# A change to a kernel

A Trainium2 kernel in raw Bass. Each change is traced through the code before it is run; then its result is given, and at the end why.

## The inputs

From the reference program:

~~~python
kernel_name = 'mk_cond_seq_d4_seqx_r4_bf9d7d'
~~~

The reference program's inputs, by name, type and shape:

~~~text
x: float32 [4, 512, 288]
cond_1152: float32 [4, 288]
L0_cond_w_adaln: float32 [288, 1728]
L0_cond_b_adaln: float32 [1728]
L0_cond_w_qkv: float32 [288, 864]
L0_cond_b_qkv: float32 [864]
L0_cond_w_proj: float32 [288, 288]
L0_cond_b_proj: float32 [288]
L0_cond_w_gate: float32 [288, 4]
L0_cond_w1: float32 [4, 288, 1152]
L0_cond_b1: float32 [4, 1152]
L0_cond_w2: float32 [4, 1152, 288]
L0_cond_b2: float32 [4, 288]
L1_cond_qkv_w: float32 [288, 864]
L1_cond_qkv_b: float32 [864]
L1_cond_out_w: float32 [288, 288]
L1_cond_out_b: float32 [288]
L1_cond_w1: float32 [288, 1152]
L1_cond_b1: float32 [1152]
L1_cond_w2: float32 [1152, 288]
L1_cond_b2: float32 [288]
L1_cond_ada_w: float32 [288, 1728]
L1_cond_ada_b: float32 [1728]
L2_cond_W_qkv: float32 [288, 864]
L2_cond_b_qkv: float32 [864]
L2_cond_W_proj: float32 [288, 288]
L2_cond_b_proj: float32 [288]
L2_cond_W_fc1: float32 [288, 1152]
L2_cond_b_fc1: float32 [1152]
L2_cond_W_fc2: float32 [1152, 288]
L2_cond_b_fc2: float32 [288]
L2_cond_W_ada: float32 [288, 1728]
L2_cond_b_ada: float32 [1728]
L3_cond_P: float32 [288, 64]
L3_cond_W: float32 [2016, 288]
L3_cond_b: float32 [2016]
~~~

## The kernel

This version passes the check below. Parts that the changes do not touch are left out, as marked.

~~~python
import concourse.bass as bass
from concourse import mybir
from contextlib import ExitStack
F32 = mybir.dt.float32
F32R = mybir.dt.float32r
U32 = mybir.dt.uint32
BF16 = mybir.dt.bfloat16
I32 = mybir.dt.int32
ALU = mybir.AluOpType
ACT = mybir.ActivationFunctionType
AX = mybir.AxisListType
ADD = bass.bass_isa.ReduceOp.add
B, N, C = 4, 512, 288
TOK = B * N
HEADS, HD = 16, 18
HID = 4 * C
EXPERTS = 4
LAYERS = 3
P = 128
TT = N // P
NT = TOK // P
KC = C // P
TAIL = C - KC * P
T3 = 3 * TAIL
TB = T3 + 2
HG = HEADS // 4
# ... lines 27 to 35 stand in the diff
LN_EPS = 1e-6
SCALE = float(HD) ** -0.5
# ... lines 38 to 63 left out
PARTS = 5
# ... lines 65 to 69 left out
PROJ_SLOTS = ((2, 6), (2, 7), (3, 0), (3, 1))
def build(nc, x, cond, layers, l3_P, l3_W, l3_b, out):
    ctx = ExitStack()
    with ctx:
        BASE = (nc.sbuf_base + 31) // 32 * 32
        top = [BASE]
        def at(name, shape, dt, offset):
            return nc.alloc_sbuf_tensor_at(name, shape, dt, offset=offset)
        def new(name, shape, dt):
            size = 2 if dt == BF16 else 4
            for n in shape[1:]:
                size *= n
            t = at(name, shape, dt, top[0])
            top[0] += (size + 31) // 32 * 32
            return t
# ... lines 85 to 89 left out
        XS = at("x_split", [P, B, 2, KC, N], F32R, xo)
# ... lines 91 to 104 stand in the diff
        L3J = at("l3_junk", [VP, C], F32, ra + 23040)
        UT0, UT1 = ra, ra + 22528
# ... lines 107 to 117 left out
        ET = at("e_t", [D3, C], F32, UT0 + 3200)
# ... lines 119 to 131 stand in the diff
        W2H = at("w2_hi", [P, HM, C], F32R, rb + 23040)
        W2L = at("w2_lo", [P, HM, C], F32R, rb + 33408)
        OH0 = at("o_hi0", [P, KC, N], F32R, rb + 40960)
        OL0 = at("o_lo0", [P, KC, N], F32R, rb + 45056)
# ... lines 136 to 157 left out
        WPH = new("wproj_hi", [P, KC, C], F32R)
        WPL = new("wproj_lo", [P, KC, C], F32R)
        WPT = new("wproj_tail", [TB, C], F32R)
# ... lines 161 to 193 left out
        CNT = small("chunks_ahead", [2, 4, EXPERTS])
# ... lines 195 to 205 left out
        MODC = new("mod_cols", [P, LAYERS, KC + 1, 4, B], F32)
        MV = new("ln_stats", [P, NT, 2], F32)
        BN6 = new("bn6", [P, TT, 6], F32)
        RST = new("rstd", [P, NT], F32)
# ... lines 210 to 218 stand in the diff
        WGR = new("wgate_raw", [P, KC + 1, EXPERTS], F32)
# ... lines 220 to 235 left out
        QC = new("qr_cols", [D3, 12], F32)
# ... lines 237 to 244 left out
        ZT = at("z_t", [D3, N], F32, ra + 22528)
        assert top[0] <= nc.sbuf_usable_end, (top[0], nc.sbuf_usable_end)
# ... lines 247 to 254 stand in the diff
        XTD = nc.dram_tensor("moe_rows_d", [TOK, C], F32, kind="Internal").ap()
        SLD = nc.dram_tensor("slot_tokens_d", [MOE_ROWS, 1], I32, kind="Internal").ap()
        YD = nc.dram_tensor("moe_out_d", [SLOT_ROWS, C], F32, kind="Internal").ap()
        def sem(name):
            return ctx.enter_context(nc.semaphore(name))
# ... lines 260 to 282 left out
        s_lo = sem("x_lo_made")
# ... lines 284 to 291 stand in the diff
        s_one = sem("ones_stored")
        s_or = sem("ones_row_loaded")
        s_ld = [sem(f"stacks_loaded{g}") for g in range(HG)]
        s_s = sem("scores_for_max")
# ... lines 296 to 302 stand in the diff
        s_ot = sem("o_t_copied")
# ... lines 304 to 379 left out
        s_zc = sem("last_z_copied")
# ... lines 381 to 387 stand in the diff
                return b if s == 0 else B + b
# ... lines 389 to 421 left out
        def qk_bank(l, b, m):
            return (0, 1, 3 if l == 2 and b == 0 else 7)[(QN * b + m) % 3]
# ... lines 424 to 432 stand in the diff
            return 16 * (4 + 8 * l)
# ... lines 434 to 437 left out
        def steps_beside(j):
            late = {0: 0, 1: 0, 2: 1, 3: 2, 4: 3, 5: 4, 6: 4, 7: 5}
            res = []
            for b in range(1, B):
                for k in range(O_STEPS):
                    at_ = HM * b - O_STEPS + k
                    if b == 1:
                        at_ = late.get(k, at_)
                    if at_ == j:
# ... lines 447 to 453 stand in the diff
            return [f for f, (a, _) in enumerate(SETS) if a == l]
        def steps_of(l):
            return UNITS * len(sets_of(l))
        def tile_pieces(j):
            t, m = divmod(j, HM)
            first, second = ((4, 6, 8), (5, 7)) if t == 0 else ((2, 5, 8), (4, 7))
# ... lines 460 to 501 left out
        def split_terms(H, L, T, XHi, XLo, XTa, wc, xc, tail):
            terms = []
            for c in range(KC):
                terms += [(H[:, c, wc], XHi[:, c, xc]), (L[:, c, wc], XHi[:, c, xc]), (H[:, c, wc], XLo[:, c, xc])]
            return terms + [(T[0:tail, wc], XTa[0:tail, xc])]
# ... lines 507 to 518 stand in the diff
        block = ctx.enter_context(nc.Block())
        @block.sync
        def _(sp):
            x_v = x.rearrange("b (t p) c -> b p t c", p=P)
            def load_k288(dst, w, bias, s):
                sp.dma_start(dst[:, 0:KC, :], w[0:KC * P, :].rearrange("(k p) n -> p k n", p=P)).then_inc(s, 16)
                for r in range(3):
                    sp.dma_start(dst[r * TAIL:(r + 1) * TAIL, KC, :], w[KC * P:C, :]).then_inc(s, 16)
                for r in range(2):
                    sp.dma_start(dst[T3 + r:T3 + r + 1, KC, :], bias.unsqueeze(0)).then_inc(s, 16)
            def load_ada(l, h):
                cols, s = slice(3 * C * h, 3 * C * (h + 1)), (s_ra, s_rb)[h]
                dst = ada(l)[h]
                sp.dma_start(dst[0:96, :, :], layers[l]["ada_w"][:, cols].rearrange("(k p) n -> p k n", p=96)).then_inc(s, 16)
# ... lines 533 to 559 left out
            def load_mods(l):
                sp.wait_ge(s_gd, mods_stored(l))
                with nc.allow_non_contiguous_dma("columns of the modulation"):
                    for h in range(2):
                        src = GD[l][3 * h:3 * h + 2]
                        dst = MODC[:, l, :, 2 * h:2 * h + 2, :].rearrange("p c v b -> p c (v b)")
# ... lines 566 to 680 left out
            with nc.allow_non_contiguous_dma("narrow gate weight"):
                sp.dma_start(WGR[:, 0:KC, :], wg[0:KC * P, :].rearrange("(k p) n -> p k n", p=P)).then_inc(s_wg, 16)
# ... lines 683 to 689 stand in the diff
                    sp.dma_start(SCD[:, 96 * k:96 * k + 96].rearrange("b p -> p b"), SC[0:96, k, :]).then_inc(s_scd, 16)
            for l in range(LAYERS):
# ... lines 692 to 723 stand in the diff
                    if l >= 1 and b == 0:
                        sp.wait_ge(*((s_cb, 2 * B) if l == 1 else (s_xr, NT * (sets_of(l - 1)[-1] + 1))))
                        load_gate(l, 1)
                    if l == 0 and b == 0:
# ... lines 728 to 743 stand in the diff
                f0 = first_set(l)
                def ffn_loads():
                    if l + 1 < LAYERS:
                        store_gates(l + 1)
                        sp.wait_ge(s_mod, l + 2)
                    else:
                        sp.wait_ge(s_wl, split_no["p", l] + 1)
                    load_w1(f0)
# ... lines 752 to 770 stand in the diff
                    load_mods(l + 1)
# ... lines 772 to 790 left out
        def _(gp):
# ... lines 792 to 805 left out
            half, mhalf, mone, nrm, sg, t_, w0, w_, rd = (QC[:, i:i + 1] for i in range(9))
# ... lines 807 to 812 left out
            def reflector(k):
                n, col = C - k, slice(k, k + 1)
# ... lines 815 to 841 left out
                step(gp.tensor_scalar(w_, w0, rd, QMN[:, col], ALU.mult, ALU.mult))
                settle()
                step(gp.tensor_tensor(QM1[:, 0, 0:C - k], pivot, w_.to_broadcast([D3, C - k]), ALU.mult))
# ... lines 845 to 854 stand in the diff
# ... lines 855 to 864 left out
# ... lines 865 to 871 stand in the diff
# ... lines 872 to 877 left out
            def scale_of_rows(b):
# ... lines 879 to 882 left out
                gp.tensor_tensor(RST[:, tiles], RST[:, tiles], MHF[:, :].to_broadcast([P, TT]), ALU.pow).then_inc(s_rs, 1)
# ... lines 884 to 895 left out
            def gather_rows(t):
# ... lines 897 to 904 left out
                for q in range(quarters(t)):
                    gp.indirect_dma_start(out=XROW[t % 2][:, q, 0:C], out_offset=None, in_=XTD[:, :],
                                          in_offset=bass.IndirectOffsetOnAxis(ap=TIX[t % 2][:, q:q + 1], axis=0)).then_inc(m_x[t % 2], 16)
            def gather(k, b):
# ... lines 909 to 915 left out
# ... lines 916 to 924 stand in the diff
# ... lines 925 to 948 left out
# ... lines 949 to 957 stand in the diff
        def _(act):
            def mod_row(g):
                if g == 0:
                    act.wait_ge(s_m0, 2)
                    act.activation(GATES[0:B, 0, :], psum[0:B, 4, 0:C], ACT.Copy).then_inc(s_gr, 1)
                    return
                act.wait_ge(s_mod, 1)
                for q in (0, 2):
                    rows = slice(32 * q, 32 * q + B)
                    act.activation(GATES[rows, 1, :], psum[rows, 4, 0:C], ACT.Copy).then_inc(s_gr, 1)
# ... lines 968 to 984 left out
            def split_hi_first(l, kind, i):
                f, (a, z) = first_set(l), FIRST_TILES[kind][i]
                if kind == "1":
                    cols = slice(P * a, P * z)
# ... lines 989 to 998 left out
            def split_hi_tile(kind, t, i):
                if kind == "1m":
                    act.wait_ge(m_ra[i], 96 * t)
                    cols = slice(3 * P * i, 3 * P * (i + 1))
# ... lines 1003 to 1113 left out
            def turned(l, s, b, chunks=range(KC + 1)):
                n = tn(l, s, b)
                for c in chunks:
# ... lines 1117 to 1120 left out
                    src = psum[0:rows, chunk_bank(n, c), :]
                    if s == 1:
                        act.wait_ge(s_pj, o_parts_free(l, b))
                        H, _, T = o_parts(l, b)
                        dst = H[:, c, :] if c < KC else T[0:T3, :]
                        act.activation(dst, src, ACT.Copy).then_inc(s_hi, 1)
                        continue
                    act.activation(FX[0:rows, c, :], src, ACT.Identity,
                                   bias=MODC[0:rows, l, c, s, b:b + 1], scale=MODC[0:rows, l, c, s + 1, b:b + 1]).then_inc(s_fx, 1)
# ... lines 1130 to 1139 stand in the diff
                for t in range(TT):
                    act.activation(y[:, t, :], y[:, t, :], ACT.Identity, scale=LG[:, TT * b + t, k:k + 1]).then_inc(s_yw, 1)
            def qk_parts(l, b):
                for m in range(QN):
# ... lines 1144 to 1152 left out
                    if m == QN - 1 and b < B - 1:
                        values(l, b, (0, 1))
                    act.wait_ge(s_qk, i + 1)
# ... lines 1156 to 1165 stand in the diff
                    values(l, b, (2, 3))
# ... lines 1167 to 1171 left out
            def values(l, b, tiles):
# ... lines 1173 to 1194 stand in the diff
                if l == 0:
# ... lines 1196 to 1211 left out
                else:
                    qk_parts(l, 0)
                    qk_parts(l, 1)
                qk_parts(l, 2)
# ... lines 1216 to 1227 stand in the diff
                f0, J = first_set(l), steps_of(l)
                split_hi_first(l, "1", 0)
                turned(l, 2, 0, (0, 1))
                o_t(l, B * HG - 1)
                split_hi_first(l, "1", 1)
                act.activation(SCT[:, 0, :], SCT[:, 1, :], ACT.Gelu_apprx_tanh)
                for j in range(J):
# ... lines 1235 to 1239 left out
                    act.activation(HF[:, i % 2, :], bk(i % 2), ACT.Gelu_apprx_tanh).then_inc(s_g, 1)
# ... lines 1241 to 1278 left out
        def _(pe):
            def products(dst, terms, stop=True):
                for n, (a, r) in enumerate(terms):
                    i = pe.matmul(dst, a, r, start=(n == 0), stop=(n == len(terms) - 1))
                return i
# ... lines 1284 to 1333 left out
            def qkv(l, b, beside=None):
                pe.wait_ge(s_lo, tn(l, 0, b) + 1)
                for m in range(QN):
# ... lines 1337 to 1349 left out
                    cols = slice(P * m, P * m + chunk(m))
                    products(psum[0:chunk(m), qk_bank(l, b, m), :], split_terms(WQH, WQL, WQT, XS[:, b, 0], XS[:, b, 1], XT[:, N * b:N * b + N],
                                                                             cols, slice(0, N), TB)).then_inc(s_qk, 1)
# ... lines 1353 to 1358 left out
                for t in range(TT):
                    i = NT * l + TT * b + t
# ... lines 1361 to 1368 stand in the diff
                if u < 0:
                    return
                if u == 0:
                    pe.wait_ge(s_fx, 3 * tn(l, 1, 0))
                    pe.wait_ge(s_ld[0], LOAD * (B * l + 1))
# ... lines 1374 to 1435 stand in the diff
                if t == 0:
                    pe.wait_ge(s_ot, 16 * l + 4 * (b + 1))
                if b == 1 and t == 0:
                    pe.wait_ge(s_e, 256 * (l + 1))
# ... lines 1440 to 1448 left out
            def proj(l, b, t):
# ... lines 1450 to 1457 left out
                terms = split_terms(WPH, WPL, WPT, *parts, slice(0, C), slice(P * t, P * t + P), TB)
# ... lines 1459 to 1709 left out
            def u_step(n):
# ... lines 1711 to 1733 left out
                else:
                    for c in range(KC + 1):
                        rows = P if c < KC else TAIL
                        dst = psum[0:rows, 3, B * D3 * c:B * D3 * (c + 1)] if c < KC else psum[0:rows, 2, 0:B * D3]
# ... lines 1738 to 1767 left out
            for l in range(LAYERS):
# ... lines 1769 to 1791 left out
# ... lines 1792 to 1811 stand in the diff
# ... lines 1812 to 1842 left out
        def _(dve):
            steps = [0]
            def link(i):
                i.then_inc(s_dv, 1)
                steps[0] += 1
                dve.wait_ge(s_dv, steps[0])
# ... lines 1849 to 1859 left out
            def mod_cols(l):
                dve.wait_ge(s_ml, 160 * l)
# ... lines 1862 to 1870 stand in the diff
                        L, rows = WQT[:, :], slice(2 * TAIL, T3 + 1)
                    dve.tensor_tensor(qkv_cols(L[rows], w, True), qkv_cols(raw[rows], w, False),
                                      qkv_cols(H[rows], w, True).bitcast(F32), ALU.subtract).then_inc(s_wl, 1)
            def split_lo(key, raw, H, L, T):
                n = split_no[key]
                dve.wait_ge(s_wsp, n + 1)
                if T is None:
                    dve.tensor_tensor(L[:, :, :], raw, H[:, :, :].bitcast(F32), ALU.subtract).then_inc(s_wl, 1)
                    return
                dve.tensor_tensor(L[:, :, :], raw[:, 0:KC, :], H[:, :, :].bitcast(F32), ALU.subtract)
                dve.tensor_tensor(T[2 * TAIL:T3 + 1, :], raw[2 * TAIL:T3 + 1, KC, :], T[2 * TAIL:T3 + 1, :].bitcast(F32), ALU.subtract).then_inc(s_wl, 1)
# ... lines 1882 to 1910 left out
            def low(l, s, b):
                n = tn(l, s, b)
                dve.wait_ge(s_hi, 3 * n + 2)
                H, L, T, cols = XS[:, b, 0], XS[:, b, 1], XT, slice(N * b, N * b + N)
# ... lines 1915 to 1917 left out
            def low_o(l, b, chunks):
                n = tn(l, 1, b)
                H, L, T = o_parts(l, b)
# ... lines 1921 to 1924 left out
                for c in chunks:
# ... lines 1926 to 1928 left out
                    else:
                        rows = slice(TAIL, 2 * TAIL)
                        i = dve.tensor_tensor(T[rows, :], psum[rows, chunk_bank(n, c), :], T[rows, :].bitcast(F32), ALU.subtract)
                    i.then_inc(s_fx, 1)
# ... lines 1933 to 1984 stand in the diff
                dve.wait_ge(s_to, i + count)
# ... lines 1986 to 1989 left out
                src = psum[:, bank:bank + count, :].rearrange("p t (h d) -> p t h d", d=32)
# ... lines 1991 to 1993 left out
                dve.tensor_tensor(rows, src[:, :, :, 0:HD], rc.unsqueeze(3).to_broadcast([P, count, HEADS, HD]), ALU.mult).then_inc(s_on, count)
# ... lines 1995 to 1997 left out
            def turned_o(l):
                n = tn(l, 1, 0)
                def hi(c):
                    rows = P if c < KC else T3
                    dve.wait_ge(s_tr, 3 * n + c + 1)
                    dst = OH0[:, c, :] if c < KC else OX0[0:T3, :]
# ... lines 2004 to 2009 left out
            def attn_add(l, b, tiles):
# ... lines 2011 to 2014 left out
                bank = proj_bank(l, b, tiles[0])
# ... lines 2016 to 2021 left out
            def first_to_ffn(l):
                o_rows(l, 0, (0, 1, 2, 3))
                turned_o(l)
                for tiles in ((0, 1), (2, 3)):
                    attn_add(l, 0, tiles)
                    stats(0, l, 2, tiles)
                if l == 0:
                    for t in range(TT):
                        i = dve.tensor_scalar(XMR[0][:, t, :], XR[:, t, :], MV[:, t, 0:1], RST[:, t:t + 1], ALU.subtract, ALU.mult)
                    i.then_inc(s_xm, 1)
                else:
                    normalise(l, 2, 0)
# ... lines 2034 to 2392 left out
            def expm_step(n):
# ... lines 2394 to 2428 left out
                else:
# ... lines 2430 to 2432 left out
                    if n == EXPM_STEPS - 1:
                        link(i)
                        for h in range(2):
                            half = slice(D3 * h, D3 * h + D3)
                            i = dve.tensor_tensor(ROT[:, 2 * h:2 * h + 2, :], RR[half, 0, :, :], ID8[half, 0:2, :], ALU.subtract)
                i.then_inc(s_pv, 1)
            def u_step(n):
# ... lines 2440 to 2462 left out
                elif n == 16:
                    i = dve.tensor_tensor(UTT[:, :], ET[:, :], psum[0:D3, 3, 0:C], ALU.subtract)
                else:
# ... lines 2466 to 2472 stand in the diff
            link(i)
# ... lines 2474 to 2480 stand in the diff
            dve.wait_ge(s_sce, 1)
# ... lines 2482 to 2493 left out
            for l in range(LAYERS):
# ... lines 2495 to 2536 left out
                else:
# ... lines 2538 to 2542 left out
                    ffn_take(sets_of(l - 1)[-1], B - 1)
# ... lines 2544 to 2559 stand in the diff
                f0, J = first_set(l), steps_of(l)
# ... lines 2561 to 2629 left out
~~~

## The check

Each version is built for the chip and then run in the instruction-level simulator with its race detector on. The run must end, and the outputs must be finite and agree with the reference within bounds. A version can fail by a data race, a semaphore race, a deadlock, NaN or inf, wrong values, a read of memory that it has not written, or a refusal by the build. The simulator fills memory that was never written with NaN and refuses most reads of bytes that still belong to an earlier tile. The race detector takes semaphore waits and drains, with what follows from them, as order. Queue order serves between TensorE's matmuls and transposes, except in the row-tile case below; on another engine it does not order a compute instruction's write after an earlier compute instruction's read, whatever the distance. It also counts as data races, when nothing orders them, two engines on one PSUM bank and 32-partition quadrant, reads included; two matmuls from different row tiles of one tiling mode into one bank and quadrant; and two Pool instructions in which different Q7 cores both read or both write the same 16 partitions, the cores being counted from each operand's start partition. A wait on an engine's compute instruction covers its earlier compute instructions. Most reads of SBUF or PSUM bytes last written under another tensor's name are refused, padding included.

## Change 1, to the kernel above

~~~diff
--- before.py
+++ after.py
@@ -27,9 +27,10 @@
 QKC = 2 * C
 QN = (QKC + P - 1) // P
 HM = HID // P
-STK = 6 * HD
+STK = 3 * HD
+VW = HD + 1
 MODW = 3 * C // 2
-PART_RUNS = [(0, 0, 3), (3, 1, 2), (5, 2, 1)]
+HALF = P // 2
 XNW = KC * P + T3
 SETS = [(1, 0), (2, 0)]
 UNITS = B * HM
@@ -91,14 +92,13 @@
         OT = at("o_t", [P, B * HG, N], F32, xo)
         XT = new("x_tail", [TB, TOK], F32R)
         ra = region(32768)
-        Q6 = at("q_stack", [STK + 1, HG, 4, N], BF16, ra)
-        K6 = at("k_stack", [STK + 1, HG, 4, N], BF16, ra + 16384)
+        Q6 = at("q_stack", [HALF + STK + 1, HG, 2, N], F32R, ra)
+        K6 = at("k_stack", [HALF + STK + 1, HG, 2, N], F32R, ra + 16384)
         XN = [at("x_norm0", [P, TT, XNW], F32, ra), at("x_norm1", [P, TT, XNW], F32, ra + 9728)]
         OH_ = at("o_hi", [P, KC, N], F32R, ra + 5632)
         FX = at("x_mod", [P, KC + 1, N], F32, ra + 16384)
         OL = at("o_lo", [P, KC, N], F32R, ra + 22528)
         OX = at("o_tail", [TB, N], F32R, ra + 26624)
-        QR = at("qk_r", [P, 2, N], F32, ra + 28672)
         HF = at("hid_f", [P, 2, N], F32, ra + 28672)
         L3W = at("l3_w", [VP, VT_, C], F32, ra)
         SCB = at("silu_c_all", [P, B, C], F32, ra + 18432)
@@ -119,13 +119,10 @@
         GG = at("u_rot", [P, KC + 1, B * D3], F32, UT0 + 4352)
         rb = region(59392)
         PE_ = at("probs", [P, TT, 4, N], F32, rb)
-        VST = at("v_stage", [P, HG, TT, 4, 32], F32, rb + 32768)
-        V = at("v", [P, NT, C], F32, rb + 40960)
         WQH = at("wqkv_hi", [P, KC, HID], F32R, rb)
         WQL = at("wqkv_lo", [P, KC, HID], F32R, rb + 13824)
         WQT = at("wqkv_tail", [TB, HID], F32R, rb + 9216)
-        PT = [at("qk_parts", [P, 3, 3, N], BF16, rb + 23040), at("qk_parts_more", [P, 2, 3, N], BF16, ra + 22528),
-              at("qk_parts_late", [P, 2, 3, N], BF16, ra + 9728)]
+        PT = at("qk_parts", [P, QN, 2, N], F32R, rb + 32768)
         W1H = at("w1_hi", [P, KC, HID], F32R, rb)
         W1L = at("w1_lo", [P, KC, HID], F32R, rb + 13824)
         W1T = at("w1_tail", [TB, HID], F32R, rb + 9216)
@@ -210,9 +207,9 @@
         RSH = new("minus_half_var", [P, TT], F32)
         RSQ = new("rstd_square", [P, TT], F32)
         RC = new("recip", [P, TT, HEADS], F32)
-        MX = new("minus_max", [P, 2, 32], BF16)
-        MXT = new("minus_max_t", [P, 2, 32], BF16)
-        ONE = new("ones_bf", [16, HG, P], BF16)
+        MX = new("minus_max", [P, 2, 32], F32R)
+        MXT = new("minus_max_t", [P, 2, 32], F32)
+        ONE = new("ones", [P, 32], F32)
         SC = new("silu_c", [97, 3, B], F32)
         SCT = new("silu_tmp", [96, 2, 3 * B], F32)
         IDN = new("ident", [P, P], F32)
@@ -247,8 +244,8 @@
         psum = ctx.enter_context(nc.psum_tensor("psum", [P, 8, 512], F32))
         def bk(i):
             return psum[:, i, :]
-        QKD = [nc.dram_tensor(f"qk_parts_d{l}", [3, B, QKC, N], BF16, kind="Internal").ap() for l in range(LAYERS)]
-        ONED = nc.dram_tensor("ones_d", [HG, 16, P], BF16, kind="Internal").ap()
+        QKD = [nc.dram_tensor(f"qk_parts_d{l}", [2, B, QKC, N], F32, kind="Internal").ap() for l in range(LAYERS)]
+        ONED = nc.dram_tensor("ones_d", [1, HG * 2 * N], F32, kind="Internal").ap()
         GD = [nc.dram_tensor(f"mods_d{l}", [6, B, C], F32, kind="Internal").ap() for l in range(LAYERS)]
         VD = nc.dram_tensor("skew_d", [B, SKEW], F32, kind="Internal").ap()
         SCD = nc.dram_tensor("silu_d", [B, C], F32, kind="Internal").ap()
@@ -284,8 +281,6 @@
         s_qk = sem("qk_products")
         s_p1 = sem("qk_part0")
         s_r1 = sem("qk_rest")
-        s_p2 = sem("qk_part1")
-        s_p3 = sem("qk_part2")
         s_pd = [sem(f"qk_parts_stored{i}") for i in range(PARTS)]
         s_vm = sem("v_products")
         s_v = sem("v_copied")
@@ -296,7 +291,6 @@
         s_mx = sem("row_max_made")
         s_mc = sem("row_max_turned")
         s_mr = [sem(f"row_max_placed{g}") for g in range(2)]
-        s_vs = sem("v_staged")
         s_st = sem("scores_t")
         s_e = sem("probs_made")
         s_av = sem("probs_used")
@@ -381,7 +375,7 @@
         s_zo = sem("last_products")
         s_fin = sem("last_added")
         s_out = sem("stored")
-        LOAD = 16 * 2 * len(PART_RUNS)
+        LOAD = 16 * 8
         MLP_COLS = 16 * (KC + 1)
         def tn(l, s, b):
             if l == 0:
@@ -424,9 +418,13 @@
         def chunk(m):
             return min(P, QKC - P * m)
         def part(i):
-            b, m = i // QN % B, i % QN
-            where = PT[0][:, m] if m < 3 else PT[1 if b < 2 else 2][:, m - 3]
-            return where[0:chunk(m)]
+            return PT[0:chunk(i % QN), i % QN]
+        def half(hf, n):
+            return slice(HALF * hf, HALF * hf + n)
+        def values_of(b, t):
+            return OT[:, HG * b:HG * b + HG, P * t:P * t + P].rearrange("p g (h d) -> p g h d", d=32)
+        def head(v):
+            return v % 2, v // 2 % 2
         def parts_in(l, b):
             return 16 * (B * l + b + 1)
         def mods_stored(l):
@@ -447,7 +445,7 @@
                         res.append((b, k))
             return res
         def score_bank(v):
-            return (4, 5, 7)[v % 3] if v < 15 else 5
+            return (4, 5, 7)[v % 3]
         def first_set(l):
             return l - 1
         def sets_of(l):
@@ -507,12 +505,12 @@
         def ada(l):
             return [ADA0, ADA[1]] if l == 0 else ADA
         QKV_CHUNKS = [(RAWQ[:, c, :], WQH[:, c, :]) for c in range(KC)] + [(RAWQ[0:TB, KC, :], WQT[:, :])]
-        def part2_on_pool(i):
-            return QN <= i < QN * B or QN * (B + 1) <= i < QN * 2 * B
         def qkv_cols(w, i, by_channel):
+            if i == 2 and by_channel:
+                return w[:, 2 * C:2 * C + HEADS * VW].rearrange("p (h d) -> p h d", d=VW)[:, :, 0:HD]
             cols = w[:, C * i:C * (i + 1)]
             if i == 2:
-                return cols
+                return cols.rearrange("p (h d) -> p h d", d=HD)
             if by_channel:
                 return cols.rearrange("p (g d h) -> p g d h", g=HG, h=4)
             return cols.rearrange("p (g h d) -> p g d h", g=HG, d=HD)
@@ -683,7 +681,7 @@
                 for r in range(2):
                     sp.dma_start(WGR[r * TAIL:(r + 1) * TAIL, KC, :], wg[KC * P:C, :]).then_inc(s_wg, 16)
             sp.wait_ge(s_cst, 2)
-            sp.dma_start(ONED.rearrange("g a p -> a g p"), ONE[:, :, :]).then_inc(s_one, 16)
+            sp.dma_start(ONED.rearrange("o (p n) -> (o p) n", p=P), ONE[:, :]).then_inc(s_one, 16)
             sp.wait_ge(s_sc, 2)
             with nc.allow_non_contiguous_dma("columns of the condition"):
                 for k in range(3):
@@ -692,32 +690,40 @@
                 if l + 1 < LAYERS:
                     sp.wait_ge(s_wl, split_no["q", l, 3 * (KC + 1) - 1] + 1)
                     load_ada(l + 1, 0)
-                def load_stacks(bb, g):
-                    for j, q, count in PART_RUNS:
-                        place = slice(HD * j, HD * (j + count))
-                        rows = [QKD[l][:, bass.ds(bb, 1), C * w + 4 * HD * g:C * w + 4 * HD * (g + 1), :].rearrange("a o (d h) t -> a (o d) (h t)", h=4) for w in range(2)]
-                        sp.dma_start(Q6[place, g, :, :].rearrange("p h t -> p (h t)"), rows[0][q:q + 1].to_broadcast([count, HD, 4 * N]).rearrange("a d n -> d a n")).then_inc(s_ld[g], 16)
-                        sp.dma_start(K6[place, g, :, :].rearrange("p h t -> p (h t)"), rows[1][0:count].rearrange("a d n -> d a n")).then_inc(s_ld[g], 16)
+                def load_stacks(i):
+                    b, g = divmod(i, HG)
+                    for hf in range(2):
+                        q, k = [QKD[l][:, b, C * w + 4 * HD * g:C * w + 4 * HD * (g + 1), :].rearrange("a (d f h) t -> f a d (h t)", f=2, h=2)[hf] for w in range(2)]
+                        twice, once = slice(HALF * hf, HALF * hf + 2 * HD), slice(HALF * hf + 2 * HD, HALF * hf + STK)
+                        Qg, Kg = [T[:, g].bitcast(F32).rearrange("p h t -> p (h t)") for T in (Q6, K6)]
+                        sp.dma_start(Qg[twice], q[0:1].to_broadcast([2, HD, 2 * N]).rearrange("a d n -> d a n")).then_inc(s_ld[g], 16)
+                        sp.dma_start(Kg[twice], k.rearrange("a d n -> d a n")).then_inc(s_ld[g], 16)
+                        sp.dma_start(Qg[once], q[1]).then_inc(s_ld[g], 16)
+                        sp.dma_start(Kg[once], k[0]).then_inc(s_ld[g], 16)
                 def parts_stored(b):
                     for i in range(PARTS):
                         sp.wait_ge(s_pd[i], parts_in(l, b))
-                ones = ONED.rearrange("g a p -> g (a p)").rearrange("(o g) (h n) -> o g h n", o=1, h=4)
+                def load_ones():
+                    for hf in range(2):
+                        row = slice(HALF * hf + STK, HALF * hf + STK + 1)
+                        sp.dma_start(K6[row].bitcast(F32).rearrange("o g h n -> o (g h n)"), ONED).then_inc(s_or, 16)
                 for b in range(B):
                     for m in range(QN):
                         i = QN * (B * l + b) + m
-                        sp.wait_ge(s_p3, i + 1)
+                        sp.wait_ge(s_r1, i + 1)
                         sp.dma_start(QKD[l][:, b, P * m:P * m + chunk(m), :].rearrange("a p t -> p a t"),
-                                     part(i)).then_inc(s_pd[m], 16)
+                                     part(i).bitcast(F32)).then_inc(s_pd[m], 16)
                         if (b, m) == (2, 0):
                             sp.wait_ge(s_one, 16)
                             sp.wait_ge(s_tr, 3 * tn(l, 1, 0))
                             sp.wait_ge(s_lo, tn(l, 1, 0))
                             parts_stored(0)
-                            load_stacks(0, 0)
-                        if (b, m) == (3, 0):
-                            parts_stored(1)
-                            sp.dma_start(K6[STK:STK + 1, 0:3, :, :], ones[:, 0:3]).then_inc(s_or, 16)
-                            load_stacks(0, 1)
+                            load_stacks(0)
+                        if (b, m) == (2, QN - 1):
+                            load_stacks(1)
+                        if (b, m) == (3, 1):
+                            load_ones()
+                            load_stacks(2)
                     if l == 0 and b == 2:
                         sp.wait_ge(s_wl, split_no["p", 0] + 1)
                         load_ada(1, 1)
@@ -728,16 +734,15 @@
                         sp.wait_ge(s_mod, 1)
                         load_k288(RAWP, layers[0]["out_w"], layers[0]["out_b"], s_rb)
                         store_gates(0)
-                def place_max(bb, g):
-                    sp.wait_ge(s_mc, 16 * l + 4 * bb + g + 1)
-                    row = Q6[STK:STK + 1, g, :, :].rearrange("o h n -> o (h n)").rearrange("o (r k p) -> o r k p", r=16, p=32)
+                def place_max(i):
+                    g = i % HG
+                    sp.wait_ge(s_mc, 16 * l + i + 1)
+                    row = Q6[STK:HALF + STK + 1:HALF, g].bitcast(F32).rearrange("f h t -> f (h t)").rearrange("f (r k p) -> f r k p", k=4, p=32)
                     for k in range(4):
                         sp.dma_start(row[:, :, k, :], MXT[32 * k:32 * k + 16, g % 2, :]).then_inc(s_mr[g % 2], 16)
                 parts_stored(B - 1)
-                load_stacks(0, 2)
-                sp.dma_start(K6[STK:STK + 1, 3:4, :, :], ones[:, 3:4]).then_inc(s_or, 16)
-                place_max(0, 0)
-                load_stacks(0, 3)
+                place_max(0)
+                load_stacks(3)
                 if l == 0:
                     load_gate(0, 0)
                     load_gate(0, 1)
@@ -752,19 +757,14 @@
                     if l + 1 < LAYERS:
                         sp.wait_ge(s_gd, mods_stored(l + 1))
                     load_w2(f0)
-                def attention_loads(bb, last, loaded=False):
-                    for g in range(HG):
-                        if not (last and g == 3):
-                            place_max(bb + (g + 1) // 4, (g + 1) % 4)
-                        if not (last and g >= 1) and not (g == 0 and loaded):
-                            sp.wait_ge(s_st, 256 * l + 16 * (4 * bb + g) + 1)
-                            load_stacks(bb + (g + 3) // 4, (g + 3) % 4)
-                        if last and g == 0:
-                            ffn_loads()
-                attention_loads(0, False, loaded=True)
-                with sp.Fori(1, B - 1) as bb:
-                    attention_loads(bb, False)
-                attention_loads(B - 1, True)
+                for i in range(B * HG):
+                    if i + 1 < B * HG:
+                        place_max(i + 1)
+                    if 1 <= i and i + 3 < B * HG:
+                        sp.wait_ge(s_st, 256 * l + 16 * i + 1)
+                        load_stacks(i + 3)
+                    if i == B * HG - HG:
+                        ffn_loads()
                 if l == 0:
                     load_mlp_cols()
                 if l + 1 < LAYERS:
@@ -845,10 +845,6 @@
                 settle()
                 step(gp.tensor_tensor(rows, rows, QM1[:, 0, 0:C - k], ALU.add))
                 settle()
-            def qk_part2(i):
-                gp.wait_ge(s_p2, i + 1)
-                r = slice(0, chunk(i % QN))
-                gp.tensor_tensor(part(i)[:, 2, :], QR[r, i % 2, :], part(i)[:, 1, :], ALU.subtract).then_inc(s_p3, 1)
             def scale_rows():
                 eye = IDN[0:D3, 0:D3].unsqueeze(1).to_broadcast([D3, 2, D3])
                 step(gp.affine_select(out=QX[:, 0, 0:D3], in_=QX[:, 0, 0:D3], compare_op=ALU.is_ge, fill=0.0, base=0,
@@ -865,7 +861,7 @@
                 settle()
                 gp.tensor_tensor(QX[:, 0, :], QX[:, 0, :], rd.to_broadcast([D3, C]), ALU.mult).then_inc(s_u, 1)
             def route_constants():
-                gp.wait_ge(s_vs, B * HG)
+                gp.wait_ge(s_pd[QN - 1], parts_in(0, B - 1))
                 gp.memset(ONES[:, :], 1.0).then_inc(s_cn, 1)
                 gp.memset(STRICT[:, :], 1.0).then_inc(s_cn, 1)
                 gp.wait_ge(s_cn, 2)
@@ -916,9 +912,6 @@
                 for t in range(TT):
                     gp.indirect_dma_start(out=YG[k, b][:, t, :], out_offset=None, in_=YD[0:first_row(READY[b]), :],
                                           in_offset=bass.IndirectOffsetOnAxis(ap=IDY[:, TT * b + t, k:k + 1], axis=0)).then_inc(s_gk[k][b], 16)
-            gp.wait_ge(s_p3, QN)
-            for i in range(QN, QN * B):
-                qk_part2(i)
             gp.wait_ge(s_pt, 1)
             def reflectors(a, z):
                 for k in range(a, z):
@@ -949,9 +942,6 @@
             for b in (1, 2, 3):
                 for k in range(2):
                     gather(k, b)
-            gp.wait_ge(s_p3, QN * (B + 1))
-            for i in range(QN * (B + 1), QN * 2 * B):
-                qk_part2(i)
             reflectors(PIVOTS[8], PIVOTS[9])
             scale_rows()
         @block.scalar
@@ -1130,10 +1120,6 @@
                     act.wait_ge(s_fx, 3 * n + c + 1)
                     dst = XS[:, b, 0, c, :] if c < KC else XT[0:T3, N * b:N * b + N]
                     act.activation(dst, FX[0:rows, c, :], ACT.Copy).then_inc(s_hi, 1)
-            def qk_part1(i):
-                act.wait_ge(s_r1, i + 1)
-                r = slice(0, chunk(i % QN))
-                act.activation(part(i)[:, 1, :], QR[r, i % 2, :], ACT.Copy).then_inc(s_p2, 1)
             def weigh(k, b):
                 act.wait_ge(s_gk[k][b], 16 * TT)
                 y = YG[k, b]
@@ -1156,10 +1142,7 @@
                     if i >= QN:
                         act.wait_ge(s_pd[m], parts_in(l, b - 1))
                     act.activation(part(i)[:, 0, :], psum[0:chunk(m), qk_bank(l, b, m), :], ACT.Copy).then_inc(s_p1, 1)
-                    if b >= 1 or m >= 1:
-                        qk_part1(i - 1)
                 if b == B - 1:
-                    qk_part1(i)
                     values(l, b, (0, 1))
                 if l == 1 and b == 0:
                     turned(l, 0, 1)
@@ -1173,22 +1156,20 @@
                 for t in tiles:
                     i = NT * l + TT * b + t
                     act.wait_ge(s_vm, i + 1)
-                    act.activation(V[:, TT * b + t, :], psum[:, 5 + i % 2, 0:C], ACT.Copy).then_inc(s_v, 1)
+                    src = psum[:, 5 + i % 2, 0:HEADS * VW].rearrange("p (g h d) -> p g h d", g=HG, d=VW)
+                    act.activation(values_of(b, t)[:, :, :, 0:VW], src, ACT.Copy).then_inc(s_v, 1)
             def o_t(l, i):
                 act.wait_ge(s_av, 64 * l + 4 * i + 4)
-                act.activation(OT[:, bass.ds(i, 1), :].rearrange("p o n -> p (o n)"), bk(6), ACT.Copy).then_inc(s_ot, 1)
-            def attention(l, bb, g, first=False):
-                i = 4 * bb + g
+                act.activation(OT[:, i, :], bk(6), ACT.Copy).then_inc(s_ot, 1)
+            def attention(l, i):
                 for v in range(16):
                     act.wait_ge(s_st, 256 * l + 16 * i + v + 1)
-                    if v % 4 == 0 and not first:
+                    if v % 4 == 0 and i >= 1:
                         act.wait_ge(s_av, 64 * l + 4 * i + v // 4 - 3)
-                    if v == 8 and first:
-                        for k in range(PARTS):
-                            act.wait_ge(s_pd[k], parts_in(l, B - 1))
-                    act.activation(PE_[:, v // 4, v % 4, :], psum[:, score_bank(v), :], ACT.Exp, scale=SCALE).then_inc(s_e, 1)
-                    if v == 8 and not first:
-                        o_t(l, 4 * bb + (g - 1))
+                    hf, pr = head(v)
+                    act.activation(PE_[:, v // 4, 2 * hf + pr, :], psum[:, score_bank(16 * i + v), :], ACT.Exp, scale=SCALE).then_inc(s_e, 1)
+                    if v == 8 and i >= 1:
+                        o_t(l, i - 1)
             act.wait_ge(s_in, 48)
             act.activation(SCT[:, 0, :], SC[0:96, :, :].rearrange("p k b -> p (k b)"), ACT.Exp, scale=-1.0).then_inc(s_sce, 1)
             for l in range(LAYERS):
@@ -1216,12 +1197,8 @@
                 qk_parts(l, 3)
                 if l + 1 < LAYERS:
                     mod_rows(l + 1)
-                attention(l, 0, 0, first=True)
-                with act.Fori(0, B - 1) as bb:
-                    for g in range(1, HG + 1):
-                        attention(l, bb, g)
-                for g in range(1, HG):
-                    attention(l, B - 1, g)
+                for i in range(B * HG):
+                    attention(l, i)
                 if l == 0:
                     moe()
                     continue
@@ -1361,8 +1338,8 @@
                     if i >= 2:
                         pe.wait_ge(s_v, i - 1)
                     terms = split_terms(WQH, WQL, WQT, XS[:, b, 0], XS[:, b, 1], XT[:, N * b:N * b + N],
-                                        slice(2 * C, 3 * C), slice(P * t, P * t + P), TB)
-                    products(psum[:, 5 + i % 2, 0:C], [(r, a) for a, r in terms]).then_inc(s_vm, 1)
+                                        slice(2 * C, 2 * C + HEADS * VW), slice(P * t, P * t + P), TB)
+                    products(psum[:, 5 + i % 2, 0:HEADS * VW], [(r, a) for a, r in terms]).then_inc(s_vm, 1)
                     if beside:
                         beside(QN + t)
             def early_scores(l, u):
@@ -1374,62 +1351,60 @@
                 need = 128 * l + u
                 if need > 0:
                     pe.wait_ge(s_mx, need)
-                for j in range(2):
-                    qt = 2 * (u % 2) + j
-                    mm = pe.matmul(psum[:, 2 + j, :], Q6[0:STK, 0, u // 2, P * qt:P * qt + P], K6[0:STK, 0, u // 2, :], start=True, stop=True)
+                pair_of_scores(0, u, 2)
+            def pair_of_scores(g, u, bank):
+                pr, qt = divmod(u, TT)
+                for hf in (1, 0):
+                    mm = pe.matmul(psum[:, bank + hf, :], Q6[half(hf, STK), g, pr, P * qt:P * qt + P], K6[half(hf, STK), g, pr, :], start=True, stop=True)
                 mm.then_inc(s_s, 1)
-            def scores(l, bb, g, u):
-                i = 4 * bb + g
+            def scores(l, i, u):
+                b, g = divmod(i, HG)
                 if u == 0:
-                    pe.wait_ge(s_ld[g], LOAD * B * l + LOAD * (bb + 1))
-                need = 128 * l + 8 * i + u - 1
-                if not isinstance(need, int) or need > 0:
-                    pe.wait_ge(s_mx, need)
-                for j in range(2):
-                    qt = 2 * (u % 2) + j
-                    mm = pe.matmul(psum[:, 2 * (u % 2) + j, :], Q6[0:STK, g, u // 2, P * qt:P * qt + P], K6[0:STK, g, u // 2, :], start=True, stop=True)
-                mm.then_inc(s_s, 1)
-            def scores_t(l, bb, g, v, first):
-                i = 4 * bb + g
-                if first and v == 0:
+                    pe.wait_ge(s_ld[g], LOAD * (B * l + b + 1))
+                pe.wait_ge(s_mx, 128 * l + 8 * i + u - 1)
+                pair_of_scores(g, u, 2 * (u % 2))
+            def scores_t(l, i, v):
+                b, g = divmod(i, HG)
+                if i == 0 and v == 0:
                     pe.wait_ge(s_or, 32 * (l + 1))
                 if v == 0:
-                    pe.wait_ge(s_mr[g % 2], 512 * l + 64 * (2 * bb + g // 2 + 1))
-                if not first or v >= 3:
-                    before = {0: -4, 1: -1, 2: -2, 15: 13}.get(v, v - 3)
-                    pe.wait_ge(s_e, 256 * l + 16 * i + before + 1)
-                kt, h = v // 4, v % 4
-                pe.matmul(psum[:, score_bank(v), :], K6[0:STK + 1, g % 4, h, P * kt:P * kt + P], Q6[0:STK + 1, g % 4, h, :], start=True, stop=True).then_inc(s_st, 1)
-            def use_probs(l, bb, g, kt, first):
-                i = 4 * bb + g
+                    pe.wait_ge(s_mr[g % 2], 64 * (8 * l + i // 2 + 1))
+                n = 16 * i + v
+                if n >= 3:
+                    pe.wait_ge(s_e, 256 * l + n - 2)
+                kt = v // 4
+                hf, pr = head(v)
+                rows = half(hf, STK + 1)
+                pe.matmul(psum[:, score_bank(n), :], K6[rows, g, pr, P * kt:P * kt + P], Q6[rows, g, pr, :], start=True, stop=True).then_inc(s_st, 1)
+            def use_probs(l, i, kt):
                 pe.wait_ge(s_e, 256 * l + 16 * i + 4 * kt + 4)
-                if kt == 0:
-                    pe.wait_ge(s_vs, 16 * l + i + 1)
-                    if not first:
-                        pe.wait_ge(s_ot, 16 * l + i)
+                if kt == 0 and i >= 1:
+                    pe.wait_ge(s_ot, 16 * l + i)
+                b, g = divmod(i, HG)
                 for h in range(4):
-                    mm = pe.matmul(psum[32 * h:32 * h + 32, 6, :], VST[:, g % 4, kt, h, :], PE_[:, kt, h, :],
+                    mm = pe.matmul(psum[32 * h:32 * h + 32, 6, :], values_of(b, kt)[:, g, h, :], PE_[:, kt, h, :],
                                    start=(kt == 0), stop=(kt == TT - 1))
                 mm.then_inc(s_av, 1)
-            def attention(l, bb, g, first=False, last=False):
+            def attention(l, i):
                 for u in range(8):
-                    scores_t(l, bb, g, 2 * u, first)
-                    if not (last and g >= 2):
-                        scores(l, bb + (g + 2) // 4, (g + 2) % 4, u)
-                    scores_t(l, bb, g, 2 * u + 1, first)
+                    scores_t(l, i, 2 * u)
+                    if i + 2 < B * HG:
+                        scores(l, i + 2, u)
+                    scores_t(l, i, 2 * u + 1)
                     if u in (5, 7):
-                        use_probs(l, bb, g, u // 2 - 2, first)
-                    elif u in (1, 3) and not first:
-                        use_probs(l, bb, g - 1, 2 + u // 2, first)
-                    if last and (g, u) == (2, 0):
+                        use_probs(l, i, u // 2 - 2)
+                    elif u in (1, 3) and i >= 1:
+                        use_probs(l, i - 1, 2 + u // 2)
+                    g = i - (B - 1) * HG
+                    if (g, u) == (2, 0):
                         pe.wait_ge(s_mx, 128 * (l + 1))
                         for t in range(TT):
                             turn_o(l, 0, t)
-                    if last and (g, u) == (2, 3):
+                    if (g, u) == (2, 3):
                         turn(l, 1, 0)
-                    if last and (g, u) in PROJ_SLOTS:
+                    if (g, u) in PROJ_SLOTS:
                         proj(l, 0, PROJ_SLOTS.index((g, u)))
-                    if last and (g, u) == (3, 7):
+                    if (g, u) == (3, 7):
                         turn_x(0) if l == 0 else turn(l, 2, 0)
             def turn_o(l, b, t):
                 i = NT * l + TT * b + t
@@ -1792,20 +1767,16 @@
                 qkv(l, 3, lambda n: early_scores(l, n - 1))
                 pe.wait_ge(s_r1, QN * B * (l + 1))
                 for u in range(8):
-                    scores(l, 0, 1, u)
+                    scores(l, 1, u)
                     if l + 1 < LAYERS and u == 1:
                         mod_rows(l + 1)
                 pe.wait_ge(s_v, NT * (l + 1))
                 if l + 1 < LAYERS:
                     pe.wait_ge(s_gr, rows_copied(l + 1))
-                attention(l, 0, 0, first=True)
-                with pe.Fori(0, B - 1) as bb:
-                    for g in range(1, HG + 1):
-                        attention(l, bb, g)
-                for g in range(1, HG):
-                    attention(l, B - 1, g, last=True)
+                for i in range(B * HG):
+                    attention(l, i)
                 for kt in (2, 3):
-                    use_probs(l, B - 1, HG - 1, kt, False)
+                    use_probs(l, B * HG - 1, kt)
                 if l == 0:
                     moe()
                     continue
@@ -1862,9 +1833,17 @@
                 for scale in (MODC[:, l, 0:KC, 1:4:2, :], MODC[0:T3, l, KC, 1:4:2, :]):
                     i = dve.tensor_scalar(scale, scale, 1.0, None, ALU.add)
                 i.then_inc(s_mc_, 1)
+            def ones_columns():
+                col = slice(2 * C + HD, 2 * C + HEADS * VW, VW)
+                for W in (WQH, WQL):
+                    dve.memset(W[:, :, col].bitcast(F32), 0.0)
+                dve.memset(WQT[0:T3, col].bitcast(F32), 0.0)
+                dve.memset(WQT[T3:TB, col].bitcast(F32), 0.5)
             def split_lo_qkv(l, w):
                 for n, (raw, H) in enumerate(QKV_CHUNKS):
                     dve.wait_ge(s_wsp, split_no["q", l, (KC + 1) * w + n] + 1)
+                    if (w, n) == (2, 0):
+                        ones_columns()
                     if n < KC:
                         L, rows = WQL[:, n, :], slice(0, P)
                     else:
@@ -1933,52 +1912,34 @@
                 if chunks[-1] == KC:
                     dve.wait_ge(s_fx, 3 * n + 3)
                     dve.sem_inc(s_lo, 1)
-            def qk_part2(i):
-                dve.wait_ge(s_p2, i + 1)
-                r = slice(0, chunk(i % QN))
-                dve.tensor_tensor(part(i)[:, 2, :], QR[r, i % 2, :], part(i)[:, 1, :], ALU.subtract).then_inc(s_p3, 1)
             def qkv(l, b, beside=None, early=False):
                 for m in range(QN):
                     i = QN * (B * l + b) + m
                     if beside:
                         beside(m)
                     if early and m >= 2:
-                        row_max(l, 0, 0, m - 2, 2)
+                        row_max(l, 0, m - 2, 2)
                     dve.wait_ge(s_p1, i + 1)
-                    if i >= 2:
-                        dve.wait_ge(s_p3, i - 1)
                     r = slice(0, chunk(m))
-                    dve.tensor_tensor(QR[r, i % 2, :], psum[r, qk_bank(l, b, m), :], part(i)[:, 0, :], ALU.subtract).then_inc(s_r1, 1)
-                    if (b >= 1 or m >= 1) and not part2_on_pool(i - 1):
-                        qk_part2(i - 1)
+                    dve.tensor_tensor(part(i)[:, 1, :], psum[r, qk_bank(l, b, m), :], part(i)[:, 0, :].bitcast(F32), ALU.subtract).then_inc(s_r1, 1)
                 if early:
-                    row_max(l, 0, 0, QN - 2, 2)
-                if b == B - 1 and not part2_on_pool(i):
-                    qk_part2(i)
-                if early:
-                    for u in range(QN - 1, 8):
-                        row_max(l, 0, 0, u, 2)
-            def row_max(l, bb, g, u, bank=None):
-                i = 4 * bb + g
+                    for u in range(QN - 2, 8):
+                        row_max(l, 0, u, 2)
+            def row_max(l, i, u, bank=None):
                 dve.wait_ge(s_s, 128 * l + 8 * i + u + 1)
                 o = 2 * (u % 2) if bank is None else bank
-                dve.tensor_reduce(MX[:, g % 2, 2 * u:2 * u + 2], psum[:, o:o + 2, :], AX.X, ALU.max, negate=True).then_inc(s_mx, 1)
-            def stage(l, bb, g):
-                i = 4 * bb + g
+                dve.tensor_reduce(MX[:, i % 2, u:u + 9:8], psum[:, o:o + 2, :], AX.X, ALU.max, negate=True).then_inc(s_mx, 1)
+            def turn_max(l, i):
                 dve.wait_ge(s_mx, 128 * l + 8 * (i + 1))
-                dve.transpose(MXT[:, g % 2, :], MX[:, g % 2, :]).then_inc(s_mc, 1)
-                src = V[:, bass.ds(TT * bb, TT), 4 * HD * g:4 * HD * (g + 1)].rearrange("p t (h d) -> p t h d", d=HD)
-                dst = VST[:, g, :, :, 0:HD]
-                dve.tensor_copy(dst, src).then_inc(s_vs, 1)
-            def attention(l, bb, last):
-                for g in range(HG):
-                    if not (last and g == 3):
-                        stage(l, bb + (g + 1) // 4, (g + 1) % 4)
-                    if last and g == 2:
-                        first_to_ffn(l)
+                dve.transpose(MXT[:, i % 2, :], MX[:, i % 2, :].bitcast(F32)).then_inc(s_mc, 1)
+            def attention(l, i):
+                if i + 1 < B * HG:
+                    turn_max(l, i + 1)
+                if i + 2 == B * HG:
+                    first_to_ffn(l)
+                if i + 2 < B * HG:
                     for u in range(8):
-                        if not (last and g >= 2):
-                            row_max(l, bb + (g + 2) // 4, (g + 2) % 4, u)
+                        row_max(l, i + 2, u)
             def o_rows(l, b, tiles):
                 n, count, bank = tn(l, 1, b), len(tiles), o_bank(l, b, tiles[0])
                 i = NT * l + TT * b + tiles[0]
@@ -2466,7 +2427,7 @@
                     dve.tensor_copy(GG[:, 0:KC, :], psum[:, 3, :].rearrange("p (c d) -> p c d", c=KC))
                     i = dve.tensor_copy(GG[0:TAIL, KC, :], psum[0:TAIL, 2, 0:B * D3])
                 i.then_inc(s_pv, 1)
-            dve.memset(ONE[:, :, :], 1.0)
+            dve.memset(ONE[:, :], 1.0)
             link(dve.memset(LOWER[:, :, :], 0.0))
             for e in range(1, EXPERTS):
                 i = dve.memset(LOWER[:, e, 0:e], 1.0)
@@ -2474,7 +2435,7 @@
             dve.memset(UO[:, :, :], 0.0)
             for i in range(16):
                 dve.memset(RAMP[:, i:i + 1], float(N * i))
-            dve.memset(MX[:, :, :], 0.0)
+            dve.memset(MX[:, :, :].bitcast(F32), 0.0)
             dve.memset(WGR[2 * TAIL:T3, KC, :], 0.0)
             dve.memset(SC[96:97, :, :], 1.0)
             dve.memset(XT[T3:TB, :].bitcast(F32), 1.0).then_inc(s_cst, 1)
@@ -2544,16 +2505,12 @@
                     qkv(l, 0, last_batch)
                     qkv(l, 1, lambda m: normalise(l, 0, B - 1) if m == 0 else None)
                     qkv(l, 2, lambda m: low(l, 0, B - 1) if m == 2 else None)
-                link(dve.memset(VST[:, :, :, :, HD:32], 0.0))
-                link(dve.memset(VST[:, :, :, :, HD:HD + 1], 1.0))
                 qkv(l, 3, early=True)
-                dve.wait_ge(s_v, NT * (l + 1))
-                stage(l, 0, 0)
+                turn_max(l, 0)
                 for u in range(8):
-                    row_max(l, 0, 1, u)
-                with dve.Fori(0, B - 1) as bb:
-                    attention(l, bb, False)
-                attention(l, B - 1, True)
+                    row_max(l, 1, u)
+                for i in range(B * HG):
+                    attention(l, i)
                 if l == 0:
                     moe()
                     continue
~~~

### Trace

1. The diff, hunk by hunk.
- Constants: `STK` becomes 54, `VW`=19, `HALF`=64, and `PART_RUNS` goes.
- `Q6`, `K6` become F32R `[119, 4, 2, 512]`; `QR` goes.
- `VST` and `V` go; `PT` becomes one F32R tensor at `rb + 32768`.
- `MX` is F32R, `MXT` F32, `ONE` `[P, 32]` F32.
- `QKD` holds 2 F32 parts; `ONED` is `[1, 4096]`.
- Semaphores `s_p2`, `s_p3`, `s_vs` go; `LOAD` is 128.
- Helpers `part`, `half`, `values_of`, `head`, `score_bank`, `qkv_cols` change.
- SP: loads per stack, two ones rows, `place_max` onto rows 54 and 118, unrolled loop.
- Pool: `qk_part2` goes; `route_constants` waits on `s_pd`.
- ACT: `qk_part1` goes; values go to `values_of`; `attention` is unrolled.
- PE: V products 304 wide, scores in two row halves, probabilities use `values_of`.
- DVE: `ones_columns`, one subtraction per part, `turn_max`, memsets of `VST` gone.

2. Sizes. `Q6` takes 4*2*512*4 = 16384 bytes, so `K6` at `ra + 16384` ends at exactly 32768. `PT` takes 5*2*512*4 = 20480, ending at rb+53248 below 59392. `PE_` ends at rb+32768, just where `PT` starts. `MX`, `MXT` grow by 128 bytes each. `ONE` shrinks from 1024 to 128 bytes. Space is fine.

3. Stack loads. One stack and half: Q hi to rows 0..35 twice, K hi and lo to the same rows, Q lo and K hi to rows 36..53. The sum is QhKh + QhKl + QlKh. Eight DMAs of 16 equal `LOAD`=128, and `s_ld[g]` is awaited at 128*(B*l+b+1), one load per batch. Initial loads are 0 to 3; the loop loads i+3 for i = 1..12, that is 4..15, each behind `s_st` at 16*i+1. At i=1, stack 4 overwrites slot 0; the first score_t of stack 1 follows all sixteen of stack 0 in PE order, and an engine wait covers the earlier ones. It closes.

4. Ones and maxima. `ONED` has 128*32 = 4096 elements = 4*2*512, matching a `K6` row. Two DMAs give `s_or` 32 per layer, awaited at 32*(l+1). `MX[:, i % 2, u:u + 9:8]` writes columns u and u+8, for hf 0 and 1. After the transpose, row 32k+u+8f holds q rows 32k.. of unit u; `row` is f, r=8, k, p, which with r=u lands at pr*512+qt*128+32k. The indexing agrees. `s_mr[g % 2]` gains 64 per stack: stack i needs 64*(8*l + i//2 + 1), consistent.

5. Row halves and banks. `pair_of_scores` sends hf 1 (start partition 64) and hf 0 (start 0) to separate banks, so different row tiles do not share one. `scores_t` reuses a bank at n and n+3, with parities swapped, but waits `s_e` at n-2, meaning exponential n-3 is done. No collision. Start partitions 0 and 64 are legal tile rows.

6. V weights. `ones_columns` writes columns 594, 613, ..., 879: one after each head's 18. `WQT[T3:TB]` gets 0.5 on two rows, and `XT[T3:TB]` is 1.0, so the product is 1. The PSUM output is 304 columns, under 512. The ones column, formerly the `VST` memset at `HD`, is replaced. The ordering of the memset against the previous user of the bytes rests on left-out lines.

7. Where V goes. `values_of(b, t)` is `OT[:, 4b:4b+4, P*t:P*t+P]`. `OT` is placed at `xo`, as is `XS` (`[P, B, 2, KC, N]`, 8192 bytes per batch). Does ACT overwrite `XS` still being read? The region of batch b, four blocks of 512, matches `XS[:, b]` block for block, and columns P*t..P*t+127 are exactly those tile t's V product reads. `qkv` on PE runs all Q/K products first, then V tiles 0..3; ACT waits `s_vm` at i+1, which covers the earlier products. Later tiles read other columns. No race here.

8. Which bytes of that region are written? ACT writes `values_of(b, t)[:, :, :, 0:VW]`: per head, elements 0..18 of 32. PE then reads `values_of(b, kt)[:, g, h, :]`, all 32 elements, as stationary operand. Who wrote elements 19..31 under the name `o_t`? For b=0, t=0, g=0, h=0 these are bytes 76..127 of partition data at `xo`. In layer 0 their last writer is the ACT copy into `XS[:, b, 0, c, :]` ("x_split"), since `dst = XS[:, b, 0, c, :]`; for g = 2, 3 it is the low part of `XS`. `o_t(l, i)` writes `OT[:, i, :]` only after `use_probs` of stack i, so not earlier. The old code had `dve.memset(VST[:, :, :, :, HD:32], 0.0)` for this padding; both memsets are removed and none takes their place in the printed lines.

9. Does harmless content excuse the read? Numerically, rows 19..31 of each 32-row output group are junk but finite, and `o_rows` uses `src[:, :, :, 0:HD]`. The check nevertheless refuses this matmul's read of bytes last written under another tensor's name, padding included. A write of elements 19..31 under the name `o_t` in the left-out lines would be needed between the last `XS` read of a tile and `use_probs`; the values function is printed whole and has none, and DVE has no printed wait on `s_vm` or `s_v` left (`dve.wait_ge(s_v, NT * (l + 1))` was removed), so such a write is implausible.

10. `o_t` itself: stack i's copy overwrites V of batch i//4, group i%4, after `s_av` at 64*l+4*i+4, all four kt used. It closes.

11. Other removals. The `s_vs` waits in PE and Pool went with their increments; `s_p3` waits in SP become `s_r1`, incremented once per part by the subtraction. ACT's reuse of `part(i)` waits `s_pd[m]` at the previous batch, and the DVE subtraction waits `s_p1` behind it. No deadlock is seen.

12. Weighing. Build legality and waits up to the attention appear sound. The first `use_probs(0, 0, 0)` of layer 0 reads padding bytes still owned by `x_split`, on every schedule. The forecast is a refused read there; the rest, values included, would agree otherwise. The remaining risk to this forecast lies in left-out lines that might write the padding.

Verdict before the run: it reads memory that it has not written, or goes out of bounds (chance of passing: 9 in 100).

### Result

The version read memory that it had not written, or went out of bounds.

~~~text
RuntimeError: Attempt to read data for sbuf tensor o_t_51 (id: 8) accessed memory that's potentially conflicting with
  - x_split_50 (line 78, 
~~~

## Trying a fix

Step 8 found it: `o_t` in the message (cut after "line 78") is `OT`, and `x_split` is `XS`, both at `xo`. Elements 19 to 31 need an `o_t` write; ACT's copy, already behind `s_vm`, is the place, since a narrower matmul would leave PSUM rows for `o_t` unwritten.

~~~diff
--- before.py
+++ after.py
@@ -1158,4 +1158,5 @@
                     act.wait_ge(s_vm, i + 1)
                     src = psum[:, 5 + i % 2, 0:HEADS * VW].rearrange("p (g h d) -> p g h d", g=HG, d=VW)
+                    act.activation(values_of(b, t)[:, :, :, VW:32], src[:, :, :, 0:32 - VW], ACT.Copy)
                     act.activation(values_of(b, t)[:, :, :, 0:VW], src, ACT.Copy).then_inc(s_v, 1)
             def o_t(l, i):
~~~

Both copies write disjoint elements of tile t, and the `s_v` increment on the second covers the first, so all 32 elements belong to `o_t` before `use_probs`. The source holds finite V products; the 13 extra output rows lie outside `src[:, :, :, 0:HD]`. No count or space changes. The main risk is a second fault that the refused read hid, in the later attention, turning or FFN lines; the patch itself probably holds. Chance of passing: 76 in 100.

The patched version passed the check.

The run confirms that filling elements 19 to 31 under `o_t` ends the refusal; the patched version was not run on a chip. It cures the fault, with no wait added, at one more ACT copy per V tile and with V values as padding instead of zeros. "Unwritten" is too wide: V products fill columns 0 to 303 of bank 6 (`5 + i % 2`); whether columns 304 to 511 of those rows are written rests on left-out lines. "Need" holds only while the read stays 32 wide.

## Why change 1 failed

The stated check decides the case: most reads of bytes last written under another tensor's name are refused, padding included, and this matmul's was. Before the change `VST` was zeroed from `HD` to 32, with column `HD` then set to one.

By the printed code only the checker objects: each stationary column feeds its own output row, the stale values are finite, and `o_rows` takes `0:HD`. By these lines the added copy ends the refused read and changes no value that is used. The body of `turn_o` and parts of `o_rows` are left out.

The trace in hindsight. The forecast of the trace was right. Step 8 decided it by comparing the width written with the width read, and by asking under which name the rest was last written. Step 6 rested on left-out lines for the memset's order against earlier users, and step 9 inferred that no left-out line fills the padding; the failing run bears out the second. The patched version, which differs only in the added ACT copy, shows that the loads, the maxima, the banks and the removed waits meet the check.

To carry over. When a change moves an operand into storage shared with another tensor, compare the bytes read, padding included, with the bytes written under the new name since the other tensor's last write there. Then either fill the rest under the new name, or narrow the read and check who first writes the output rows it no longer produces.
